# A change to a kernel

A Trainium2 kernel in Tile for eight cores. Each change is traced through the code before it is run; then its result is given, and at the end why.

## The inputs

The reference program's inputs, by name, type and shape, before any split over the cores:

~~~text
x: bfloat16 [2708, 128]
adj: bfloat16 [2708, 2708]
L0_gnn_Wq: bfloat16 [128, 128]
L0_gnn_bq: bfloat16 [128]
L0_gnn_Wk: bfloat16 [128, 128]
L0_gnn_bk: bfloat16 [128]
L0_gnn_Wv: bfloat16 [128, 128]
L0_gnn_bv: bfloat16 [128]
L0_gnn_Ws: bfloat16 [128, 128]
L0_gnn_bs: bfloat16 [128]
L0_gnn_Wb: bfloat16 [384, 1]
L1_gnn_msg_w: bfloat16 [128, 256]
L1_gnn_msg_b: bfloat16 [128]
L1_gnn_upd_w: bfloat16 [128, 256]
L1_gnn_upd_b: bfloat16 [128]
L1_gnn_ln_w: bfloat16 [128]
L1_gnn_ln_b: bfloat16 [128]
~~~

## The kernel

This version passes the check below.

~~~python
import numpy as np
import ml_dtypes
from concourse import mybir
import concourse.bass as bass
N = 2708
D = 128
NP = 8
R = 113
CS = 341
NT = NP * CS
NB = 11
G = NT // NB
GP = CS // NB
TT = 13
SL = TT * 128
KT = [(0, 5), (5, 9), (9, 13)]
GRP = [([0], 0, 5, 636), ([1, 2], 5, 13, 1020)]
BIG = -1e30
CAP = 2000.0
MAGIC = 1.5 * 2.0 ** 23
Alu = mybir.AluOpType
Act = mybir.ActivationFunctionType
AX = mybir.AxisListType
F32 = mybir.dt.float32
F16 = mybir.dt.float16
BF = mybir.dt.bfloat16
I32 = mybir.dt.int32
U32 = mybir.dt.uint32
U16 = mybir.dt.uint16
def input_shard_spec():
    return {}
def _consts():
    p = np.arange(128)
    b16 = np.zeros((128, 776), np.float32)
    b16[:, 0:128] = np.eye(128)
    b16[:, 128:256] = (p[:, None] < p[None, :])
    b16[:, 256:384] = (p[:, None] <= p[None, :])
    for h in range(4):
        b16[32 * h:32 * h + 32, 384 + 64 + h] = 1.0
    b16[:, 512 + 64:512 + 68] = BIG
    b16[:, 640:768] = (p[:, None] % 16 == p[None, :] % 16)
    b16[:, 768:776] = (p[:, None] // 16 == np.arange(8)[None, :])
    f32 = np.zeros((128, 204), np.float32)
    f32[:, 0:88] = np.tile((np.arange(NB) != 0).astype(np.float32), 8)[None, :]
    kk = np.concatenate([np.arange(b - a) for a, b in KT])
    f32[:, 88:101] = p[:, None] + 128 * kk[None, :]
    f32[:, 101:114] = f32[:, 88:101] + 0.5
    f32[:, 114] = p + 1
    f32[:, 115:203] = np.tile(np.arange(NB, dtype=np.int32), 8)[None, :].view(np.float32)
    ids = np.arange(8, dtype=np.float32).reshape(8, 1)
    return b16.astype(ml_dtypes.bfloat16), f32, ids
def pieces(a, b):
    return [(o, min(512, b - o)) for o in range(a, b, 512)]
def kernel(tc, ins, outs):
    nc = tc.nc
    V, S, P, PE, SY = nc.vector, nc.scalar, nc.gpsimd, nc.tensor, nc.sync
    out = outs[0]
    x, adj = ins["x"], ins["adj"]
    cb, cf, cid = _consts()
    db, df, did = (nc.inline_tensor(a, name=n) for a, n in ((cb, "cb"), (cf, "cf"), (cid, "cid")))
    with tc.sbuf_pool(name="w", bufs=1) as w, tc.sbuf_pool(name="wk", bufs=2) as wk, \
            tc.psum_pool(name="ps", bufs=1) as ps:
        def psum(tag, shape, dt=F32, bufs=1):
            return ps.tile(shape, dt, name=tag, tag=tag, bufs=bufs)
        bc = w.tile([128, 776], BF, name="bc")
        fc = w.tile([128, 204], F32, name="fc")
        xs = w.tile([128, 3, 1024], BF, name="xs")
        adjt = [w.tile([128, NT], BF, name=f"adjt{t}") for t in range(3)]
        xo = w.tile([128, 3, D], BF, name="xo")
        S.dma_start(out=bc[:], in_=db[:, :])
        P.memset(xs[64:96, 2, 512:1024], 0.0)
        P.memset(xo[96:128, :, :], 0.0)
        pid = SY.partition_id()
        SY.dma_start(out=adjt[0][0:R, 0:N], in_=adj[bass.DynSlice(pid, R, 24), :])
        SY.dma_start(out=xs[:, 0:2, :], in_=x[0:2048, :].rearrange("(t p q) f -> p t (q f)", t=2, q=8))
        SY.dma_start(out=adjt[1][0:R, 0:N], in_=adj[bass.DynSlice(pid + 8, R, 24), :])
        SY.dma_start(out=xs[0:82, 2, :], in_=x[2048:2704, :].rearrange("(p q) f -> p (q f)", q=8))
        SY.dma_start(out=xs[82:83, 2, 0:512], in_=x[2704:2708, :].rearrange("(p q) f -> p (q f)", q=4))
        S.dma_start(out=fc[:], in_=df[:, :])
        SY.dma_start(out=adjt[2][0:112, 0:N], in_=adj[bass.DynSlice(pid + 16, 112, 24), :])
        lastrow = pid % 4 + 2704
        SY.dma_start(out=adjt[2][112:113, 0:N], in_=adj[bass.DynSlice(lastrow, 1), :])
        for t in range(3):
            n = R if t < 2 else 112
            SY.dma_start(out=xo[0:n, t, :], in_=x[bass.DynSlice(pid + 8 * t, n, 24), :])
        SY.dma_start(out=xo[112:113, 2, :], in_=x[bass.DynSlice(lastrow, 1), :])
        Wq = w.tile([128, 2, D], BF, name="Wqs")
        Wk = w.tile([128, D], BF, name="Wk")
        Wv = w.tile([128, D], BF, name="Wv")
        brow = w.tile([1, 5, D], BF, name="brow")
        SY.dma_start(out=Wq[:, 0, :], in_=ins["L0_gnn_Wq"][:, :])
        SY.dma_start(out=Wq[:, 1, :], in_=ins["L0_gnn_Ws"][:, :])
        SY.dma_start(out=Wk[:], in_=ins["L0_gnn_Wk"][:, :])
        for k, nm in enumerate(["L0_gnn_bq", "L0_gnn_bs"]):
            SY.dma_start(out=brow[0:1, k, :], in_=ins[nm][:].rearrange("(o f) -> o f", o=1))
        bkc16 = w.tile([128, 1], BF, name="bkc16")
        SY.dma_start(out=bkc16[:], in_=ins["L0_gnn_bk"][:].rearrange("(f o) -> f o", o=1))
        SY.dma_start(out=Wv[:], in_=ins["L0_gnn_Wv"][:, :])
        SY.dma_start(out=brow[0:1, 2, :], in_=ins["L0_gnn_bv"][:].rearrange("(o f) -> o f", o=1))
        Wb3 = w.tile([128, 3, D], BF, name="Wb3")
        SY.dma_start(out=Wb3[:], in_=ins["L0_gnn_Wb"][:, :].rearrange("(k f) o -> (o k) f", k=3).partition_broadcast(128))
        mw = w.tile([128, 256], BF, name="mw")
        uw = w.tile([128, 256], BF, name="uw")
        SY.dma_start(out=mw[:], in_=ins["L1_gnn_msg_w"][:, :])
        SY.dma_start(out=uw[:], in_=ins["L1_gnn_upd_w"][:, :])
        for k, nm in ((3, "L1_gnn_msg_b"), (4, "L1_gnn_upd_b")):
            SY.dma_start(out=brow[0:1, k, :], in_=ins[nm][:].rearrange("(o f) -> o f", o=1))
        lnw = w.tile([128, 2, D], BF, name="lnw")
        SY.dma_start(out=lnw[:, 0, :], in_=ins["L1_gnn_ln_w"][:].partition_broadcast(128))
        SY.dma_start(out=lnw[:, 1, :], in_=ins["L1_gnn_ln_b"][:].partition_broadcast(128))
        pidc = w.tile([128, 1], F32, name="pidc")
        SY.dma_start(out=pidc[:], in_=did[bass.DynSlice(pid, 1), :].rearrange("a b -> (a b)").partition_broadcast(128))
        ident = bc[:, 0:128]
        tri = bc[:, 128:256]
        tri1 = bc[:, 256:384]
        bow = bc[:, 384:512]
        mkw = bc[:, 512:640]
        wrapm = bc[:, 640:768]
        blk = bc[:, 768:776]
        nfirst = fc[:, 0:88]
        ecol = fc[:, 88:101]
        ebias = fc[:, 101:114]
        rid = fc[:, 114:115]
        shf = fc[:, 115:203].bitcast(I32).rearrange("p (t b) -> p t b", b=NB)
        dum = w.tile([128, 512], BF, name="dum")
        V.memset(dum[:], 0.0)
        sm = ps.tile([128, 512], F32, name="sm")
        pk = ps.tile([128, 512], F32, name="pk")
        pdum = psum("pf", [128, 512], F32, 2)
        for _ in range(14):
            PE.matmul(pdum[:], dum[:, 0:128], dum[:], start=True, stop=True)
        S.preload_act_table_set("natural_log_exp_and_others")
        for t in range(3):
            V.memset(adjt[t][:, N:NT], 0.0)
        capt = w.tile([128, G], F16, name="capt")
        V.memset(capt[:], CAP - 40.0)
        magic = w.tile([128, 2], F32, name="magic")
        V.memset(magic[:, 0:1], MAGIC)
        V.memset(magic[:, 1:2], -MAGIC)
        onesb = w.tile([1, 128], BF, name="onesb")
        V.memset(onesb[:], 1.0)
        iE0 = w.tile([128, 640], F16, name="iE0")
        P.iota(iE0[:], [[1, 640]], base=0, channel_multiplier=0, allow_small_or_imprecise_dtypes=True)
        iE = w.tile([128, 640], F16, name="iE")
        V.tensor_scalar(iE[:], iE0[:], 0.5, None, Alu.add)
        xT = w.tile([128, NP, CS], BF, name="xT")
        P.memset(xT[:, :, 339:341], 0.0)
        xe = w.tile([128, SL, 1], BF, name="xe")
        for (_, k0, k1, gn) in GRP:
            P.memset(xe[:, k0 * 128 + gn:k1 * 128, :], 0.0)
        mhalf = w.tile([128, 1], F32, name="mhalf")
        P.memset(mhalf[:], -0.5)
        epsc = w.tile([128, 1], F32, name="epsc")
        P.memset(epsc[:], 1e-5)
        x1oT = w.tile([128, CS], BF, name="x1oT")
        P.memset(x1oT[:, 339:341], 0.0)
        x1c = w.tile([128, 3, 128], BF, name="x1c")
        P.memset(x1c[:, :, R:128], 0.0)
        st = [w.tile([128, 648], BF, name=f"st{t}") for t in range(3)]
        for t in range(3):
            E = (KT[t][1] - KT[t][0]) * 128
            P.memset(st[t][:, E:E + 1], 1.0)
        wsb = [w.tile([128, G + 1], F16, name=f"wsb{t}") for t in range(3)]
        R2 = [w.tile([128, G + 1], F16, name=f"R2{t}") for t in range(3)]
        for t in range(3):
            P.memset(wsb[t][:, 0:1], 0.0)
            P.memset(R2[t][:, 0:1], 0.0)
        sid = w.tile([128, NB + 1, 128], F16, name="sid")
        for b in range(NB):
            V.tensor_scalar(sid[:, b, :], ident, float(2048 + 2 ** b if b else 2048), None, Alu.mult)
        V.tensor_copy(sid[:, NB, :], ident)
        halfr = w.tile([1, 128 + G], F16, name="halfr")
        P.memset(halfr[0:1, 0:128], -1023.5)
        P.memset(halfr[0:1, 128:128 + G], 1.0)
        R3 = w.tile([128, 3, 2], F16, name="R3")
        idf = w.tile([128, 64], F32, name="idf")
        V.tensor_copy(idf[:], ident[:, 0:64])
        def table(q0):
            pt = psum("b2", [128, 4, 512], BF, 2)
            for q in range(4):
                for ct in range(3):
                    n = 128 if ct < 2 else 83
                    PE.transpose(pt[:, q, ct * 128:ct * 128 + n], xs[0:n, ct, (q0 + q) * 128:(q0 + q + 1) * 128],
                                 ident[0:n, 0:n])
            S.copy(xT[:, q0:q0 + 4, 0:339], pt[:, :, 0:339])
        ST = w.tile([128, SL], F16, name="ST")
        Sm = w.tile([128, TT, 128], BF, name="Sm")
        idxw = w.tile([128, TT * 8], U16, name="idxw")
        Gs = w.tile([128, TT], F32, name="Gs")
        V2 = w.tile([128, TT], F32, name="V2")
        bs = w.tile([128, TT], F32, name="bs")
        ro = w.tile([128, TT, 2], F32, name="ro")
        tot = w.tile([128, 3], F16, name="tot")
        offs = w.tile([128, 3, 2], F32, name="offs")
        R1 = [w.tile([128, 512], F16, name=f"R1{t}") for t in range(3)]
        mask = [w.tile([128, NT], BF, name=f"mask{t}") for t in range(3)]
        def pkv(t):
            return pk[:, (t % 2) * 256:(t % 2) * 256 + G]
        def words(t):
            V.tensor_scalar(mask[t][0:R, :], adjt[t][0:R, :], 0.0, None, Alu.not_equal)
            mv = mask[t][0:R, :].rearrange("p (c q) -> p q c", q=8)
            PE.matmul(pkv(t), halfr[0:1, 0:128], halfr[0:1, 128:128 + G], start=True, stop=False)
            for b in range(NB):
                PE.matmul(pkv(t), sid[0:R, b, :], mv[:, :, b::NB], start=False, stop=False)
            PE.matmul(pkv(t), sid[0:R, NB, :], mv[:, :, 0::NB], start=False, stop=True)
            mf = wk.tile([128, G], F32, name="mf")
            S.activation(mf[:], pkv(t), Act.Identity, bias=magic[:, 0:1], scale=1.0 / 2048)
            with nc.allow_low_precision(reason="counts are integers, exact up to the slot capacity"):
                S.activation(R2[t][:, 1:G + 1], mf[:], Act.Identity, bias=magic[:, 1:2], accum_out=tot[:, t:t + 1])
        def select(t):
            PE.matmul(sm[:, 2 * t:2 * t + 1], tri, tot[:, t:t + 1], start=True, stop=True)
            PE.matmul(sm[:, 2 * t + 1:2 * t + 2], tri1, tot[:, t:t + 1], start=True, stop=True)
            V.tensor_scalar(offs[:, t, :], sm[:, 2 * t:2 * t + 2], CAP, None, Alu.min)
            k0, k1 = KT[t]
            E = (k1 - k0) * 128
            cl = wk.tile([128, 640], F16, name="cl")
            V.tensor_scalar(cl[:, 0:E], iE[:, 0:E], offs[:, t, 0:1], offs[:, t, 1:2], Alu.max, Alu.min)
            V.tensor_tensor(ST[:, k0 * 128:k1 * 128], cl[:, 0:E], iE[:, 0:E], Alu.is_equal)
            S.copy(R1[t][:, 0:1], offs[:, t, 0:1])
            S.copy(R3[:, t, 1:2], offs[:, t, 0:1])
            V.tensor_tensor_scan(R1[t][:, 1:G], capt[:, 0:G - 1], R2[t][:, 1:G], offs[:, t, 0:1], Alu.min, Alu.add)
            V.scalar_tensor_tensor(wsb[t][:, 1:G + 1], pkv(t), 1.0 / 2048, R2[t][:, 1:G + 1], Alu.mult, Alu.subtract)
            V.tensor_tensor(R1[t][:, G:2 * G], wsb[t][:, 1:G + 1], wsb[t][:, 0:G], Alu.subtract)
            P.tensor_scalar(st[t][:, 0:E], iE0[:, 0:E], offs[:, t, 0:1], None, Alu.is_equal)
        def fetch(t, a, b):
            for k in range(a, b):
                lh = ST[:, k * 128:(k + 1) * 128]
                pf = psum("pf", [128, 512], F32, 2)
                PE.matmul(pf[:, 0:2 * G], lh, R1[t][:, 0:2 * G], start=True, stop=False)
                PE.matmul(pf[:, G:2 * G], lh, R2[t][:, 0:G], start=False, stop=True)
                sg = wk.tile([128, G], BF, name="sg", bufs=3)
                S.activation(sg[:], pf[:, 0:G], Act.Sign, bias=ebias[:, k:k + 1], scale=-1.0,
                             accum_out=Gs[:, k:k + 1])
                jk = wk.tile([128, G], BF, name="jk")
                V.scalar_tensor_tensor(jk[:], sg[:], 1.0, pf[:, G:2 * G], Alu.add, Alu.mult,
                                       accum_out=V2[:, k:k + 1])
        def rowof(t):
            k0, k1 = KT[t]
            for k in range(k0, k1):
                PE.matmul(sm[:, 8 + 2 * k:10 + 2 * k], ST[:, k * 128:(k + 1) * 128], R3[:, t, :], start=True, stop=True)
            V.tensor_copy(ro[:, k0:k1, :], sm[:, 8 + 2 * k0:8 + 2 * k1].rearrange("p (t c) -> p t c", c=2))
        def decode(grp):
            tiles, k0, k1, gn = grp
            T = k1 - k0
            sl = slice(k0, k1)
            Vi = wk.tile([128, 8], I32, name="Vi")
            V.tensor_scalar(Vi[:, 0:T], V2[:, sl], 1024.0, 1023.5, Alu.mult, Alu.add)
            kin = wk.tile([128, 8], F32, name="kin")
            V.tensor_tensor(kin[:, 0:T], ecol[:, sl], ro[:, sl, 1], Alu.subtract)
            cx = wk.tile([128, 8], I32, name="cx")
            V.tensor_scalar(cx[:, 0:T], Vi[:, 0:T], 11, None, Alu.arith_shift_right)
            bits = wk.tile([128, 8, NB], I32, name="bits")
            V.tensor_tensor(bits[:, 0:T, :], Vi[:, 0:T].unsqueeze(2).to_broadcast([128, T, NB]),
                            shf[:, 0:T, :], Alu.logical_shift_right)
            V.tensor_scalar(bits[:, 0:T, :], bits[:, 0:T, :], 1, None, Alu.bitwise_and)
            V.tensor_tensor(kin[:, 0:T], kin[:, 0:T], cx[:, 0:T], Alu.subtract)
            cb_ = wk.tile([128, 8, NB], F32, name="cb_")
            V.tensor_tensor_scan(cb_[:, 0:T, :].rearrange("p t b -> p (t b)"), nfirst[:, 0:T * NB],
                                 bits[:, 0:T, :].rearrange("p t b -> p (t b)"), 0.0, Alu.mult, Alu.add)
            V.tensor_tensor(cb_[:, 0:T, :], cb_[:, 0:T, :], kin[:, 0:T].unsqueeze(2).to_broadcast([128, T, NB]),
                            Alu.is_le)
            V.tensor_reduce(bs[:, sl], cb_[:, 0:T, :], AX.X, Alu.add)
            jf = wk.tile([128, 8], F16, name="jf")
            V.scalar_tensor_tensor(jf[:, 0:T], Gs[:, sl], NB * 0.5, bs[:, sl], Alu.mult, Alu.add)
            rw = wk.tile([128, 8, 8], F16, name="rw")
            V.tensor_tensor(rw[:, 0:T, :], jf[:, 0:T].unsqueeze(2).to_broadcast([128, T, 8]),
                            blk.unsqueeze(1).to_broadcast([128, T, 8]), Alu.mult)
            pw = sm[:, 40 + k0 * 8:40 + k1 * 8]
            PE.matmul(pw[:, 0:T * 8], wrapm, rw[:, 0:T, :].rearrange("p t q -> p (t q)"), start=True, stop=True)
            V.tensor_scalar(idxw[:, k0 * 8:k1 * 8], pw[:, 0:T * 8], float(NB * (G - 2) // 2), float(NT - 1),
                            Alu.add, Alu.min)
        def gather(grp, table):
            tiles, k0, k1, gn = grp
            P.indirect_copy(xe[:, k0 * 128:k0 * 128 + gn, :], table[:].rearrange("p q (c o) -> p (q c) o", o=1),
                            idxw[:, k0 * 8:k1 * 8], True)
        for t in range(3):
            P.tensor_copy(R3[:, t, 0:1], rid)
        Qs = w.tile([128, SL], F16, name="Qs")
        xoT = w.tile([128, 3, 128], BF, name="xoT")
        qs = w.tile([128, 3, D], F16, name="qs")
        xr = w.tile([128, 3, D], F32, name="xr")
        wT = w.tile([128, 4, D], BF, name="wT")
        def own():
            pt = psum("pf", [128, 1024], BF, 2)
            for t in range(3):
                PE.transpose(pt[:, t * 128:(t + 1) * 128], xo[:, t, :], ident)
            S.copy(xoT[:].rearrange("p t f -> p (t f)"), pt[:, 0:384])
        def queries():
            pq = psum("b2", [128, 4, 256], F32, 2)
            for t in range(3):
                PE.matmul(pq[:, t, :], xoT[:, t, :], Wq[:].rearrange("p a f -> p (a f)"), start=True, stop=False)
                PE.matmul(pq[:, t, :], onesb[:], brow[0:1, 0:2, :].rearrange("o a f -> o (a f)"), start=False, stop=True)
            S.copy(qs[:], pq[:, 0:3, 0:128])
            S.copy(xr[:], pq[:, 0:3, 128:256])
        def weights():
            pt = psum("pf", [128, 1024], BF, 2)
            for k in range(4):
                src = (mw if k < 2 else uw)[:, (k % 2) * 128:(k % 2) * 128 + 128]
                PE.transpose(pt[:, k * 128:(k + 1) * 128], src, ident)
            S.copy(wT[:].rearrange("p t f -> p (t f)"), pt[:, 0:512])
        bkc = w.tile([128, 1], F32, name="bkc")
        P.tensor_copy(bkc[:], bkc16[:])
        Qs = w.tile([128, SL], F16, name="Qs")
        def qedge(grp):
            tiles, k0, k1, gn = grp
            pq = psum("b2", [128, 1024], F32, 2)
            for t in tiles:
                a, b = KT[t]
                for (o, n) in pieces(a * 128, b * 128):
                    PE.matmul(pq[:, o - k0 * 128:o - k0 * 128 + n], qs[:, t, :], ST[:, o:o + n], start=True, stop=True)
            S.copy(Qs[:, k0 * 128:k1 * 128], pq[:, 0:(k1 - k0) * 128])
        brkA = w.tile([8, 640], F32, name="brkA")
        brkB = w.tile([64, 512], F32, name="brkB")
        def breaks(grp):
            tiles, k0, k1, gn = grp
            M, E, brk = (8, 640, brkA) if len(tiles) == 1 else (64, 512, brkB)
            pb = psum("b2", [128, 1024], F32, 2)
            for (o, n) in pieces(0, E):
                for i, t in enumerate(tiles):
                    lo = E - o - n + 1
                    PE.matmul(pb[0:M, o:o + n], mkw[:, 64 - 32 * i:64 - 32 * i + M], st[t][:, o:o + n],
                              start=(i == 0), stop=False)
                    PE.matmul(pb[0:M, o:o + n], mkw[:, 60 - 32 * i:60 - 32 * i + M], st[t][:, lo:lo + n][:, ::-1],
                              start=False, stop=(i == len(tiles) - 1))
            S.copy(brk[:], pb[0:M, 0:E])
        def onehot(grp):
            tiles, k0, k1, gn = grp
            for k in range(k0, k1):
                V.tensor_scalar(Sm[:, k, :], iE0[:, 1:129], ro[:, k, 0:1], None, Alu.is_equal)
        with tc.manual_schedule(engines={mybir.EngineType.PE}):
            words(0)
            table(0)
            select(0)
            table(4)
            words(1)
            fetch(0, 0, 2)
            select(1)
            fetch(0, 2, 5)
            rowof(0)
            words(2)
            decode(GRP[0])
            gather(GRP[0], xT)
            fetch(1, 5, 7)
            select(2)
            fetch(1, 7, 9)
            rowof(1)
            own()
            fetch(2, 9, 11)
            queries()
            fetch(2, 11, 13)
            rowof(2)
            qedge(GRP[0])
            breaks(GRP[0])
            decode(GRP[1])
            gather(GRP[1], xT)
            weights()
            onehot(GRP[0])
            qedge(GRP[1])
            breaks(GRP[1])
            onehot(GRP[1])
        nw13 = w.tile([128, D], F32, name="nw13")
        w23 = w.tile([128, D], F32, name="w23")
        nzx = w.tile([128, 3], F32, name="nzx")
        P.tensor_tensor(nw13[:], Wb3[:, 0, :], Wb3[:, 2, :], Alu.add)
        P.tensor_scalar(nw13[:], nw13[:], -1.0, None, Alu.mult)
        P.tensor_tensor(w23[:], Wb3[:, 2, :], Wb3[:, 1, :], Alu.subtract)
        jk2 = w.tile([128, 3, D], F32, name="jk2")
        for t in range(3):
            V.scalar_tensor_tensor(jk2[:, t, :], xr[:, t, :], 1.0, w23[:], Alu.mult, Alu.mult, accum_out=nzx[:, t:t + 1])
        x1 = w.tile([128, 3, D], F32, name="x1")
        x1b = w.tile([128, 3, D], BF, name="x1b")
        SC = float(1.0 / np.sqrt(32.0))
        mv0 = w.tile([128, 3, 2], F32, name="mv0")
        rs0 = w.tile([128, 3], F32, name="rs0")
        def layer0(grp):
            tiles, k0, k1, gn = grp
            nt, T = len(tiles), k1 - k0
            s0, s1 = k0 * 128, k1 * 128
            TK = T // nt
            M, E, brk = (8, 640, brkA) if nt == 1 else (64, 512, brkB)
            xeT = xe[:].rearrange("p e o -> p (e o)")
            pr = wk.tile([128, 1024], BF, name="pr")
            pkk = psum("b2", [128, 1024], F32, 2)
            for (o, n) in pieces(s0, s1):
                PE.matmul(pkk[:, o - s0:o - s0 + n], Wk[:], xeT[:, o:o + n], start=True, stop=True)
                V.scalar_tensor_tensor(pr[:, o - s0:o - s0 + n], pkk[:, o - s0:o - s0 + n], bkc[:], Qs[:, o:o + n],
                                       Alu.add, Alu.mult)
            pl = psum("b2", [128, 1024], F32, 2)
            for (o, n) in pieces(0, E):
                for i, t in enumerate(tiles):
                    pi = pr[:, i * 512:i * 512 + E]
                    lo = E - o - n
                    PE.matmul(pl[0:M, o:o + n], bow[:, 64 - 32 * i:64 - 32 * i + M], pi[:, o:o + n],
                              start=(i == 0), stop=False)
                    PE.matmul(pl[0:M, o:o + n], bow[:, 60 - 32 * i:60 - 32 * i + M], pi[:, lo:lo + n][:, ::-1],
                              start=False, stop=(i == nt - 1))
            fb = wk.tile([64, 640], F32, name="fb")
            V.tensor_tensor_scan(fb[0:M, 0:E], brk[:], pl[0:M, 0:E], BIG, Alu.add, Alu.max)
            ple = sm[:, 160 + 4 * k0:160 + 4 * k1]
            for k in range(T):
                PE.matmul(ple[:, 4 * k:4 * k + 4], pr[:, k * 128:(k + 1) * 128], bow[:, 64:68], start=True, stop=True)
            ls = wk.tile([128, 8, 4], F32, name="ls")
            S.copy(ls[:, 0:T, :], ple[:, 0:4 * T].rearrange("p (t h) -> p t h", h=4))
            fr = wk.tile([64, 640], F32, name="fr")
            S.copy(fr[0:M, 0:E], fb[0:M, 0:E][:, ::-1])
            pm = psum("pf", [128, 512], F32, 2)
            pmv = pm[:, 0:TK * 2 * M].rearrange("p (t a c) -> p t a c", a=2, c=M)
            for k in range(TK):
                PE.transpose(pmv[:, k, 0, :], fb[0:M, k * 128:(k + 1) * 128], idf[0:M, 0:M])
            for k in range(TK):
                PE.transpose(pmv[:, k, 1, :], fr[0:M, k * 128:(k + 1) * 128], idf[0:M, 0:M])
            d1 = wk.tile([128, 8, 4], F32, name="d1")
            for i in range(nt):
                sl = slice(i * TK, (i + 1) * TK)
                V.tensor_tensor(d1[:, sl, :], ls[:, sl, :], pmv[:, :, 0, 32 * i:32 * i + 4], Alu.subtract)
            for i in range(nt):
                sl = slice(i * TK, (i + 1) * TK)
                V.tensor_tensor(ls[:, sl, :], ls[:, sl, :], pmv[:, :, 1, 32 * i + 4:32 * i + 8], Alu.subtract)
            V.tensor_tensor(d1[:, 0:T, :], d1[:, 0:T, :], ls[:, 0:T, :], Alu.min)
            pv = wk.tile([128, 8, 132], BF, name="pv")
            S.activation(pv[:, 0:T, 128:132], d1[:, 0:T, :], Act.Exp, scale=SC)
            pvp = psum("b2", [128, 1024], F32, 2)
            for (o, n) in pieces(0, T * 128):
                a, nk = o // 128, n // 128
                PE.matmul(pvp[:, o:o + n].rearrange("p (t f) -> p t f", f=128), onesb[:],
                          brow[0:1, 2:3, :].to_broadcast([1, nk, D]), start=True, stop=False)
                for k in range(a, a + nk):
                    PE.matmul(pvp[:, k * 128:(k + 1) * 128], xeT[:, s0 + k * 128:s0 + (k + 1) * 128], Wv[:],
                              start=False, stop=(k == a + nk - 1))
                V.tensor_tensor(pv[:, a:a + nk, 0:128].rearrange("p t (h c) -> p t h c", h=4),
                                pvp[:, o:o + n].rearrange("p (t h c) -> p t h c", h=4, c=32),
                                pv[:, a:a + nk, 128:132].unsqueeze(3).to_broadcast([128, nk, 4, 32]), Alu.mult)
            pa = pk
            for i, t in enumerate(tiles):
                a, b = KT[t]
                for k in range(a, b):
                    PE.matmul(pa[:, i * 132:i * 132 + 132], Sm[:, k, :], pv[:, k - k0, :], start=(k == a), stop=(k == b - 1))
            t0 = tiles[0]
            ts = slice(t0, t0 + nt)
            pav = pa[:, 0:nt * 132].rearrange("p (t f) -> p t f", f=132)
            den = wk.tile([128, 2, 4], F32, name="den")
            V.tensor_scalar(den[:, 0:nt, :], pav[:, :, 128:132], 1e-30, None, Alu.max)
            V.reciprocal(den[:, 0:nt, :], den[:, 0:nt, :])
            ob = wk.tile([128, 2, D], F32, name="ob")
            z = wk.tile([128, 2], F32, name="z")
            for i in range(nt):
                V.tensor_tensor(ob[:, i, :].rearrange("p (c h) -> p h c", h=4),
                                pav[:, i, 0:128].rearrange("p (h c) -> p h c", h=4),
                                den[:, i, :].unsqueeze(2).to_broadcast([128, 4, 32]), Alu.mult)
            jk = wk.tile([128, 2, D], F32, name="jk3")
            for i in range(nt):
                V.scalar_tensor_tensor(jk[:, i, :], ob[:, i, :], 1.0, nw13[:], Alu.mult, Alu.mult, accum_out=z[:, i:i + 1])
            V.tensor_tensor(z[:, 0:nt], z[:, 0:nt], nzx[:, ts], Alu.add)
            V.tensor_scalar(z[:, 0:nt], z[:, 0:nt], 80.0, None, Alu.min)
            S.activation(z[:, 0:nt], z[:, 0:nt], Act.Exp)
            y = wk.tile([128, 2, D], F32, name="y")
            V.tensor_tensor(y[:, 0:nt, :], xr[:, ts, :], ob[:, 0:nt, :], Alu.subtract)
            V.tensor_tensor(ob[:, 0:nt, :], ob[:, 0:nt, :], xo[:, ts, :], Alu.add)
            V.tensor_scalar(z[:, 0:nt], z[:, 0:nt], 1.0, None, Alu.add)
            V.reciprocal(z[:, 0:nt], z[:, 0:nt])
            for i in range(nt):
                V.scalar_tensor_tensor(y[:, i, :], y[:, i, :], z[:, i:i + 1], ob[:, i, :], Alu.mult, Alu.add)
            st6 = wk.tile([128, 2, 6], F32, name="st6")
            for i in range(nt):
                V.bn_stats(st6[:, i, :], y[:, i, :])
            for i in range(nt):
                V.bn_aggr(mv0[:, t0 + i, :], st6[:, i, :])
            S.activation(rs0[:, ts], mv0[:, ts, 1], Act.Ln, bias=epsc[:])
            S.activation(rs0[:, ts], rs0[:, ts], Act.Exp, scale=-0.5)
            for i, t in enumerate(tiles):
                V.tensor_scalar(x1b[:, t, :], y[:, i, :], mv0[:, t, 0:1], rs0[:, t:t + 1], Alu.subtract, Alu.mult)
            pt = psum("pf", [128, 1024], BF, 2)
            for i, t in enumerate(tiles):
                PE.transpose(pt[:, i * 128:(i + 1) * 128], x1b[:, t, :], ident)
            S.copy(x1oT[:, 0:339].rearrange("p (r t) -> p t r", t=3)[:, ts, :],
                   pt[:, 0:nt * 128].rearrange("p (t r) -> p t r", r=128)[:, :, 0:R])
            for i, t in enumerate(tiles):
                V.tensor_scalar(x1[:, t, :], y[:, i, :], mv0[:, t, 0:1], rs0[:, t:t + 1], Alu.subtract, Alu.mult)
        layer0(GRP[0])
        layer0(GRP[1])
        x1T = w.tile([128, NP, CS], BF, name="x1T")
        with tc.collective(replica_groups=[list(range(8))], shared_outs=[x1T[:]], sems=1) as cc:
            (recv,) = cc.sems
            cc.remote_dma_broadcast_einops(x1T[:], x1oT[:], remote_sem=recv, repeat="R p f -> S p R f")
            cc.wait_inc(recv, 16, acquire=[x1T[:]])
        gi = w.tile([128, TT], I32, name="gi")
        V.tensor_scalar(gi[:], Gs[:], 0.5, float(G // 2 - 1), Alu.mult, Alu.add)
        pj = w.tile([128, TT], I32, name="pj")
        V.tensor_scalar(pj[:], gi[:], 1058.0, None, Alu.mult)
        V.tensor_scalar(pj[:], pj[:], 15, None, Alu.arith_shift_right)
        cj = w.tile([128, TT], F32, name="cj")
        V.scalar_tensor_tensor(cj[:], pj[:], -float(GP), gi[:], Alu.mult, Alu.add)
        V.scalar_tensor_tensor(cj[:], cj[:], float(NB), bs[:], Alu.mult, Alu.add)
        V.scalar_tensor_tensor(cj[:], cj[:], 8.0, pj[:], Alu.mult, Alu.add)
        V.tensor_scalar(cj[:], cj[:], float(N - 1), None, Alu.min)
        ir = w.tile([128, TT], F32, name="ir")
        V.tensor_scalar(ir[:], ro[:, :, 0], 24.0, pidc[:], Alu.mult, Alu.add)
        for t in range(3):
            a, b = KT[t]
            V.tensor_scalar(ir[:, a:b], ir[:, a:b], float(8 * t - 24), 0.0, Alu.add, Alu.max)
        V.tensor_scalar(ir[:], ir[:], float(N - 1), None, Alu.min)
        fi = w.tile([128, TT], U32, name="fi")
        V.scalar_tensor_tensor(fi[:], ir[:], float(N), cj[:], Alu.mult, Alu.add)
        ae = w.tile([128, TT], BF, name="ae")
        for k in range(TT):
            P.indirect_dma_start(out=ae[:, k:k + 1], out_offset=None,
                                 in_=adj[:, :].rearrange("a b -> (a b)").rearrange("(a o) -> a o", o=1),
                                 in_offset=bass.IndirectOffsetOnAxis(ap=fi[:, k:k + 1], axis=0))
        Sa = w.tile([128, TT, 128], BF, name="Sa")
        aef = w.tile([128, TT], F32, name="aef")
        for (_, k0, k1, gn) in GRP:
            V.tensor_copy(aef[:, k0:k1], ae[:, k0:k1])
            for k in range(k0, k1):
                V.tensor_scalar(Sa[:, k, :], Sm[:, k, :], aef[:, k:k + 1], None, Alu.mult)
        ss = w.tile([128, 3, D], F16, name="ss")
        yo = w.tile([128, 3, D], BF, name="yo")
        x1p = w.tile([128, 3, D], F32, name="x1p")
        V.tensor_copy(x1c[:, :, 0:R], x1oT[:, 0:339].rearrange("p (r t) -> p t r", t=3))
        pmb = psum("pf", [128, 512], F32, 2)
        for t in range(3):
            PE.matmul(pmb[:, t * 128:(t + 1) * 128], x1c[:, t, :], wT[:, 0, :], start=True, stop=False)
            PE.matmul(pmb[:, t * 128:(t + 1) * 128], onesb[:], brow[0:1, 3, :], start=False, stop=True)
        S.copy(ss[:].rearrange("p t f -> p (t f)"), pmb[:, 0:384])
        V.tensor_tensor(x1p[:], x1[:], lnw[:, 1:2, :].to_broadcast([128, 3, D]), Alu.add)
        mv1 = w.tile([128, 3, 2, 2], F32, name="mv1")
        rs1 = w.tile([128, 3, 2], F32, name="rs1")
        def norm(src, i, t, c):
            st6 = wk.tile([128, 6], F32, name="st61")
            V.bn_stats(st6[:], src)
            V.bn_aggr(mv1[:, t, c, :], st6[:])
            tmp = wk.tile([128, 1], F32, name="ve")
            V.tensor_scalar(tmp[:], mv1[:, t, c, 1:2], 1e-5, None, Alu.add)
            P.tensor_tensor(rs1[:, t, c:c + 1], tmp[:], mhalf[:], Alu.pow)
        def layer1(grp):
            tiles, k0, k1, gn = grp
            nt, T = len(tiles), k1 - k0
            s0, s1 = k0 * 128, k1 * 128
            xeT = xe[:].rearrange("p e o -> p (e o)")
            g = wk.tile([128, 8, D], BF, name="g")
            ph = psum("b2", [128, 1024], F32, 2)
            for t in tiles:
                for k in range(*KT[t]):
                    c = slice(k * 128, (k + 1) * 128)
                    PE.matmul(ph[:, (k - k0) * 128:(k - k0 + 1) * 128], ST[:, c], ss[:, t, :], start=True, stop=False)
                    PE.matmul(ph[:, (k - k0) * 128:(k - k0 + 1) * 128], xeT[:, c], wT[:, 1, :], start=False, stop=True)
            for (o, n) in pieces(0, T * 128):
                S.activation(g[:].rearrange("p t f -> p (t f)")[:, o:o + n], ph[:, o:o + n], Act.Gelu)
            for i, t in enumerate(tiles):
                a, b = KT[t]
                pg = psum("pf", [128, 512], F32, 2)
                for k in range(a, b):
                    PE.matmul(pg[:, 0:128], g[:, k - k0, :], Sa[:, k, :], start=(k == a), stop=(k == b - 1))
                ag = wk.tile([128, 128], BF, name="ag")
                V.tensor_copy(ag[:], pg[:, 0:128])
                pu = pk[:, t * 128:(t + 1) * 128]
                PE.matmul(pu[:, 0:128], x1c[:, t, :], wT[:, 2, :], start=True, stop=False)
                PE.matmul(pu[:, 0:128], onesb[:], brow[0:1, 4, :], start=False, stop=False)
                PE.matmul(pu[:, 0:128], ag[:], wT[:, 3, :], start=False, stop=True)
                h = wk.tile([128, D], F32, name="h")
                S.activation(h[:], pu[:, 0:128], Act.Gelu)
                V.tensor_tensor(h[:], h[:], x1[:, t, :], Alu.add)
                norm(h[:], i, t, 0)
                V.scalar_tensor_tensor(h[:], h[:], mv1[:, t, 0, 0:1], lnw[:, 0, :], Alu.subtract, Alu.mult)
                V.scalar_tensor_tensor(h[:], h[:], rs1[:, t, 0:1], x1p[:, t, :], Alu.mult, Alu.add)
                norm(h[:], i, t, 1)
                V.tensor_scalar(yo[:, t, :], h[:], mv1[:, t, 1, 0:1], rs1[:, t, 1:2], Alu.subtract, Alu.mult)
        gather(GRP[1], x1T)
        gather(GRP[0], x1T)
        layer1(GRP[1])
        layer1(GRP[0])
        ev = w.tile([R, 3, NP, D], BF, name="ev")
        with tc.collective(replica_groups=[list(range(8))], shared_outs=[ev[:]], sems=1) as cc:
            (recv,) = cc.sems
            cc.remote_dma_broadcast_einops(ev[:], yo[0:R], remote_sem=recv, repeat="R p t f -> S p t R f")
            cc.wait_inc(recv, 16, acquire=[ev[:]])
        SY.dma_start(out=out[0:2688, :].rearrange("(r t q) c -> r (t q c)", t=3, q=8),
                     in_=ev[0:112].rearrange("p t q f -> p (t q f)"))
        SY.dma_start(out=out[2688:2708, :].rearrange("(o a) c -> o (a c)", o=1),
                     in_=ev[112:113].rearrange("p t q f -> p (t q f)")[:, 0:20 * D])
~~~

## The check

Each version is built for the chip and then run in the instruction-level simulator with its race detector on. The run must end, and the outputs must be finite and agree with the reference within bounds. A version can fail by a data race, a semaphore race, a deadlock, NaN or inf, wrong values, a read of memory that it has not written, or a refusal by the build. The simulator fills memory that was never written with NaN and refuses most reads of bytes that still belong to an earlier tile. Tile gives a tile its slot at its first write; tiles of one tag take their slots in the order in which the code first writes them, while other ready work may be reordered; a deadlock over slots is found when the kernel is built.

## Change 1, to the kernel above

~~~diff
--- before.py
+++ after.py
@@ -12,6 +12,7 @@
 G = NT // NB
 GP = CS // NB
 TT = 13
+NPS = 6
 SL = TT * 128
 KT = [(0, 5), (5, 9), (9, 13)]
 GRP = [([0], 0, 5, 636), ([1, 2], 5, 13, 1020)]
@@ -34,7 +35,7 @@
     b16 = np.zeros((128, 776), np.float32)
     b16[:, 0:128] = np.eye(128)
     b16[:, 128:256] = (p[:, None] < p[None, :])
-    b16[:, 256:384] = (p[:, None] <= p[None, :])
+    b16[:, 256:384] = -0.5 * (1.0 * (p[:, None] < p[None, :]) + (p[:, None] <= p[None, :]))
     for h in range(4):
         b16[32 * h:32 * h + 32, 384 + 64 + h] = 1.0
     b16[:, 512 + 64:512 + 68] = BIG
@@ -72,14 +73,14 @@
         P.memset(xo[96:128, :, :], 0.0)
         pid = SY.partition_id()
         SY.dma_start(out=adjt[0][0:R, 0:N], in_=adj[bass.DynSlice(pid, R, 24), :])
-        SY.dma_start(out=xs[:, 0:2, :], in_=x[0:2048, :].rearrange("(t p q) f -> p t (q f)", t=2, q=8))
         SY.dma_start(out=adjt[1][0:R, 0:N], in_=adj[bass.DynSlice(pid + 8, R, 24), :])
-        SY.dma_start(out=xs[0:82, 2, :], in_=x[2048:2704, :].rearrange("(p q) f -> p (q f)", q=8))
-        SY.dma_start(out=xs[82:83, 2, 0:512], in_=x[2704:2708, :].rearrange("(p q) f -> p (q f)", q=4))
         S.dma_start(out=fc[:], in_=df[:, :])
         SY.dma_start(out=adjt[2][0:112, 0:N], in_=adj[bass.DynSlice(pid + 16, 112, 24), :])
         lastrow = pid % 4 + 2704
         SY.dma_start(out=adjt[2][112:113, 0:N], in_=adj[bass.DynSlice(lastrow, 1), :])
+        SY.dma_start(out=xs[0:82, 2, :], in_=x[2048:2704, :].rearrange("(p q) f -> p (q f)", q=8))
+        SY.dma_start(out=xs[82:83, 2, 0:512], in_=x[2704:2708, :].rearrange("(p q) f -> p (q f)", q=4))
+        SY.dma_start(out=xs[:, 0:2, :], in_=x[0:2048, :].rearrange("(t p q) f -> p t (q f)", t=2, q=8))
         for t in range(3):
             n = R if t < 2 else 112
             SY.dma_start(out=xo[0:n, t, :], in_=x[bass.DynSlice(pid + 8 * t, n, 24), :])
@@ -126,7 +127,7 @@
         V.memset(dum[:], 0.0)
         sm = ps.tile([128, 512], F32, name="sm")
         pk = ps.tile([128, 512], F32, name="pk")
-        pdum = psum("pf", [128, 512], F32, 2)
+        pdum = psum("pf", [128, 512], F32, NPS)
         for _ in range(14):
             PE.matmul(pdum[:], dum[:, 0:128], dum[:], start=True, stop=True)
         S.preload_act_table_set("natural_log_exp_and_others")
@@ -176,13 +177,13 @@
         idf = w.tile([128, 64], F32, name="idf")
         V.tensor_copy(idf[:], ident[:, 0:64])
         def table(q0):
-            pt = psum("b2", [128, 4, 512], BF, 2)
-            for q in range(4):
+            pt = psum("pf", [128, 2, 512], BF, NPS)
+            for q in range(2):
                 for ct in range(3):
                     n = 128 if ct < 2 else 83
                     PE.transpose(pt[:, q, ct * 128:ct * 128 + n], xs[0:n, ct, (q0 + q) * 128:(q0 + q + 1) * 128],
                                  ident[0:n, 0:n])
-            S.copy(xT[:, q0:q0 + 4, 0:339], pt[:, :, 0:339])
+            S.copy(xT[:, q0:q0 + 2, 0:339], pt[:, :, 0:339])
         ST = w.tile([128, SL], F16, name="ST")
         Sm = w.tile([128, TT, 128], BF, name="Sm")
         idxw = w.tile([128, TT * 8], U16, name="idxw")
@@ -191,13 +192,14 @@
         bs = w.tile([128, TT], F32, name="bs")
         ro = w.tile([128, TT, 2], F32, name="ro")
         tot = w.tile([128, 3], F16, name="tot")
-        offs = w.tile([128, 3, 2], F32, name="offs")
+        offs = w.tile([128, 3, 3], F32, name="offs")
         R1 = [w.tile([128, 512], F16, name=f"R1{t}") for t in range(3)]
         mask = [w.tile([128, NT], BF, name=f"mask{t}") for t in range(3)]
         def pkv(t):
-            return pk[:, (t % 2) * 256:(t % 2) * 256 + G]
+            return sm[:, 256:256 + G] if t == 2 else pk[:, t * 256:t * 256 + G]
+        def masks(t):
+            V.tensor_scalar(mask[t][0:R, :], adjt[t][0:R, :], 0.0, None, Alu.not_equal)
         def words(t):
-            V.tensor_scalar(mask[t][0:R, :], adjt[t][0:R, :], 0.0, None, Alu.not_equal)
             mv = mask[t][0:R, :].rearrange("p (c q) -> p q c", q=8)
             PE.matmul(pkv(t), halfr[0:1, 0:128], halfr[0:1, 128:128 + G], start=True, stop=False)
             for b in range(NB):
@@ -207,25 +209,28 @@
             S.activation(mf[:], pkv(t), Act.Identity, bias=magic[:, 0:1], scale=1.0 / 2048)
             with nc.allow_low_precision(reason="counts are integers, exact up to the slot capacity"):
                 S.activation(R2[t][:, 1:G + 1], mf[:], Act.Identity, bias=magic[:, 1:2], accum_out=tot[:, t:t + 1])
-        def select(t):
+        def prefix(t):
             PE.matmul(sm[:, 2 * t:2 * t + 1], tri, tot[:, t:t + 1], start=True, stop=True)
             PE.matmul(sm[:, 2 * t + 1:2 * t + 2], tri1, tot[:, t:t + 1], start=True, stop=True)
-            V.tensor_scalar(offs[:, t, :], sm[:, 2 * t:2 * t + 2], CAP, None, Alu.min)
+        def select(t):
             k0, k1 = KT[t]
             E = (k1 - k0) * 128
+            V.tensor_scalar(offs[:, t, 0:2], sm[:, 2 * t:2 * t + 2], CAP, -CAP, Alu.min, Alu.max)
+            V.tensor_scalar(offs[:, t, 2:3], tot[:, t:t + 1], 0.5, None, Alu.mult)
             cl = wk.tile([128, 640], F16, name="cl")
-            V.tensor_scalar(cl[:, 0:E], iE[:, 0:E], offs[:, t, 0:1], offs[:, t, 1:2], Alu.max, Alu.min)
-            V.tensor_tensor(ST[:, k0 * 128:k1 * 128], cl[:, 0:E], iE[:, 0:E], Alu.is_equal)
+            S.activation(cl[:, 0:E], iE[:, 0:E], Act.Abs, bias=offs[:, t, 1:2])
             S.copy(R1[t][:, 0:1], offs[:, t, 0:1])
             S.copy(R3[:, t, 1:2], offs[:, t, 0:1])
             V.tensor_tensor_scan(R1[t][:, 1:G], capt[:, 0:G - 1], R2[t][:, 1:G], offs[:, t, 0:1], Alu.min, Alu.add)
+            V.tensor_scalar(ST[:, k0 * 128:k1 * 128], cl[:, 0:E], offs[:, t, 2:3], None, Alu.is_lt)
+            P.tensor_scalar(st[t][:, 0:E], iE0[:, 0:E], offs[:, t, 0:1], None, Alu.is_equal)
+        def diffs(t):
             V.scalar_tensor_tensor(wsb[t][:, 1:G + 1], pkv(t), 1.0 / 2048, R2[t][:, 1:G + 1], Alu.mult, Alu.subtract)
             V.tensor_tensor(R1[t][:, G:2 * G], wsb[t][:, 1:G + 1], wsb[t][:, 0:G], Alu.subtract)
-            P.tensor_scalar(st[t][:, 0:E], iE0[:, 0:E], offs[:, t, 0:1], None, Alu.is_equal)
         def fetch(t, a, b):
             for k in range(a, b):
                 lh = ST[:, k * 128:(k + 1) * 128]
-                pf = psum("pf", [128, 512], F32, 2)
+                pf = psum("pf", [128, 512], F32, NPS)
                 PE.matmul(pf[:, 0:2 * G], lh, R1[t][:, 0:2 * G], start=True, stop=False)
                 PE.matmul(pf[:, G:2 * G], lh, R2[t][:, 0:G], start=False, stop=True)
                 sg = wk.tile([128, G], BF, name="sg", bufs=3)
@@ -281,83 +286,89 @@
         xr = w.tile([128, 3, D], F32, name="xr")
         wT = w.tile([128, 4, D], BF, name="wT")
         def own():
-            pt = psum("pf", [128, 1024], BF, 2)
+            pt = psum("pf", [128, 1024], BF, NPS)
             for t in range(3):
                 PE.transpose(pt[:, t * 128:(t + 1) * 128], xo[:, t, :], ident)
             S.copy(xoT[:].rearrange("p t f -> p (t f)"), pt[:, 0:384])
         def queries():
-            pq = psum("b2", [128, 4, 256], F32, 2)
-            for t in range(3):
-                PE.matmul(pq[:, t, :], xoT[:, t, :], Wq[:].rearrange("p a f -> p (a f)"), start=True, stop=False)
-                PE.matmul(pq[:, t, :], onesb[:], brow[0:1, 0:2, :].rearrange("o a f -> o (a f)"), start=False, stop=True)
-            S.copy(qs[:], pq[:, 0:3, 0:128])
-            S.copy(xr[:], pq[:, 0:3, 128:256])
+            for a, dst in ((0, qs), (1, xr)):
+                pq = psum("pf", [128, 4, 128], F32, NPS)
+                PE.matmul(pq[:, 0:3, :], onesb[:], brow[0:1, a:a + 1, :].to_broadcast([1, 3, D]), start=True, stop=False)
+                for t in range(3):
+                    PE.matmul(pq[:, t, :], xoT[:, t, :], Wq[:, a, :], start=False, stop=(t == 2))
+                S.copy(dst[:], pq[:, 0:3, :])
         def weights():
-            pt = psum("pf", [128, 1024], BF, 2)
+            pt = psum("pf", [128, 1024], BF, NPS)
             for k in range(4):
                 src = (mw if k < 2 else uw)[:, (k % 2) * 128:(k % 2) * 128 + 128]
                 PE.transpose(pt[:, k * 128:(k + 1) * 128], src, ident)
             S.copy(wT[:].rearrange("p t f -> p (t f)"), pt[:, 0:512])
-        bkc = w.tile([128, 1], F32, name="bkc")
-        P.tensor_copy(bkc[:], bkc16[:])
         Qs = w.tile([128, SL], F16, name="Qs")
         def qedge(grp):
             tiles, k0, k1, gn = grp
-            pq = psum("b2", [128, 1024], F32, 2)
             for t in tiles:
                 a, b = KT[t]
                 for (o, n) in pieces(a * 128, b * 128):
-                    PE.matmul(pq[:, o - k0 * 128:o - k0 * 128 + n], qs[:, t, :], ST[:, o:o + n], start=True, stop=True)
-            S.copy(Qs[:, k0 * 128:k1 * 128], pq[:, 0:(k1 - k0) * 128])
+                    pq = psum("pf", [128, 512], F32, NPS)
+                    PE.matmul(pq[:, 0:n], qs[:, t, :], ST[:, o:o + n], start=True, stop=True)
+                    S.copy(Qs[:, o:o + n], pq[:, 0:n])
         brkA = w.tile([8, 640], F32, name="brkA")
         brkB = w.tile([64, 512], F32, name="brkB")
         def breaks(grp):
             tiles, k0, k1, gn = grp
             M, E, brk = (8, 640, brkA) if len(tiles) == 1 else (64, 512, brkB)
-            pb = psum("b2", [128, 1024], F32, 2)
             for (o, n) in pieces(0, E):
+                pb = psum("pf", [128, 512], F32, NPS)
                 for i, t in enumerate(tiles):
                     lo = E - o - n + 1
-                    PE.matmul(pb[0:M, o:o + n], mkw[:, 64 - 32 * i:64 - 32 * i + M], st[t][:, o:o + n],
+                    PE.matmul(pb[0:M, 0:n], mkw[:, 64 - 32 * i:64 - 32 * i + M], st[t][:, o:o + n],
                               start=(i == 0), stop=False)
-                    PE.matmul(pb[0:M, o:o + n], mkw[:, 60 - 32 * i:60 - 32 * i + M], st[t][:, lo:lo + n][:, ::-1],
+                    PE.matmul(pb[0:M, 0:n], mkw[:, 60 - 32 * i:60 - 32 * i + M], st[t][:, lo:lo + n][:, ::-1],
                               start=False, stop=(i == len(tiles) - 1))
-            S.copy(brk[:], pb[0:M, 0:E])
+                S.copy(brk[:, o:o + n], pb[0:M, 0:n])
         def onehot(grp):
             tiles, k0, k1, gn = grp
             for k in range(k0, k1):
                 V.tensor_scalar(Sm[:, k, :], iE0[:, 1:129], ro[:, k, 0:1], None, Alu.is_equal)
-        with tc.manual_schedule(engines={mybir.EngineType.PE}):
+        with tc.manual_schedule(engines={mybir.EngineType.PE, mybir.EngineType.DVE}):
+            masks(0)
             words(0)
-            table(0)
+            masks(1)
+            words(1)
+            prefix(0)
+            masks(2)
+            words(2)
+            for q0 in range(0, NP, 2):
+                table(q0)
+            diffs(0)
             select(0)
-            table(4)
-            words(1)
-            fetch(0, 0, 2)
+            prefix(1)
+            diffs(1)
             select(1)
-            fetch(0, 2, 5)
+            fetch(0, 0, 5)
             rowof(0)
-            words(2)
+            prefix(2)
             decode(GRP[0])
             gather(GRP[0], xT)
-            fetch(1, 5, 7)
+            diffs(2)
             select(2)
-            fetch(1, 7, 9)
+            fetch(1, 5, 9)
             rowof(1)
             own()
-            fetch(2, 9, 11)
+            fetch(2, 9, 13)
+            rowof(2)
             queries()
-            fetch(2, 11, 13)
-            rowof(2)
-            qedge(GRP[0])
-            breaks(GRP[0])
             decode(GRP[1])
             gather(GRP[1], xT)
-            weights()
-            onehot(GRP[0])
-            qedge(GRP[1])
-            breaks(GRP[1])
-            onehot(GRP[1])
+        bkc = w.tile([128, 1], F32, name="bkc")
+        P.tensor_copy(bkc[:], bkc16[:])
+        qedge(GRP[0])
+        breaks(GRP[0])
+        onehot(GRP[0])
+        weights()
+        qedge(GRP[1])
+        breaks(GRP[1])
+        onehot(GRP[1])
         nw13 = w.tile([128, D], F32, name="nw13")
         w23 = w.tile([128, D], F32, name="w23")
         nzx = w.tile([128, 3], F32, name="nzx")
@@ -380,22 +391,24 @@
             M, E, brk = (8, 640, brkA) if nt == 1 else (64, 512, brkB)
             xeT = xe[:].rearrange("p e o -> p (e o)")
             pr = wk.tile([128, 1024], BF, name="pr")
-            pkk = psum("b2", [128, 1024], F32, 2)
             for (o, n) in pieces(s0, s1):
-                PE.matmul(pkk[:, o - s0:o - s0 + n], Wk[:], xeT[:, o:o + n], start=True, stop=True)
-                V.scalar_tensor_tensor(pr[:, o - s0:o - s0 + n], pkk[:, o - s0:o - s0 + n], bkc[:], Qs[:, o:o + n],
+                pkk = psum("pf", [128, 512], F32, NPS)
+                PE.matmul(pkk[:, 0:n], Wk[:], xeT[:, o:o + n], start=True, stop=True)
+                V.scalar_tensor_tensor(pr[:, o - s0:o - s0 + n], pkk[:, 0:n], bkc[:], Qs[:, o:o + n],
                                        Alu.add, Alu.mult)
-            pl = psum("b2", [128, 1024], F32, 2)
+            fb = wk.tile([64, 640], F32, name="fb")
+            prev = BIG
             for (o, n) in pieces(0, E):
+                pl = psum("pf", [128, 512], F32, NPS)
                 for i, t in enumerate(tiles):
                     pi = pr[:, i * 512:i * 512 + E]
                     lo = E - o - n
-                    PE.matmul(pl[0:M, o:o + n], bow[:, 64 - 32 * i:64 - 32 * i + M], pi[:, o:o + n],
+                    PE.matmul(pl[0:M, 0:n], bow[:, 64 - 32 * i:64 - 32 * i + M], pi[:, o:o + n],
                               start=(i == 0), stop=False)
-                    PE.matmul(pl[0:M, o:o + n], bow[:, 60 - 32 * i:60 - 32 * i + M], pi[:, lo:lo + n][:, ::-1],
+                    PE.matmul(pl[0:M, 0:n], bow[:, 60 - 32 * i:60 - 32 * i + M], pi[:, lo:lo + n][:, ::-1],
                               start=False, stop=(i == nt - 1))
-            fb = wk.tile([64, 640], F32, name="fb")
-            V.tensor_tensor_scan(fb[0:M, 0:E], brk[:], pl[0:M, 0:E], BIG, Alu.add, Alu.max)
+                V.tensor_tensor_scan(fb[0:M, o:o + n], brk[:, o:o + n], pl[0:M, 0:n], prev, Alu.add, Alu.max)
+                prev = fb[0:M, o + n - 1:o + n]
             ple = sm[:, 160 + 4 * k0:160 + 4 * k1]
             for k in range(T):
                 PE.matmul(ple[:, 4 * k:4 * k + 4], pr[:, k * 128:(k + 1) * 128], bow[:, 64:68], start=True, stop=True)
@@ -403,7 +416,7 @@
             S.copy(ls[:, 0:T, :], ple[:, 0:4 * T].rearrange("p (t h) -> p t h", h=4))
             fr = wk.tile([64, 640], F32, name="fr")
             S.copy(fr[0:M, 0:E], fb[0:M, 0:E][:, ::-1])
-            pm = psum("pf", [128, 512], F32, 2)
+            pm = psum("pf", [128, 512], F32, NPS)
             pmv = pm[:, 0:TK * 2 * M].rearrange("p (t a c) -> p t a c", a=2, c=M)
             for k in range(TK):
                 PE.transpose(pmv[:, k, 0, :], fb[0:M, k * 128:(k + 1) * 128], idf[0:M, 0:M])
@@ -419,16 +432,16 @@
             V.tensor_tensor(d1[:, 0:T, :], d1[:, 0:T, :], ls[:, 0:T, :], Alu.min)
             pv = wk.tile([128, 8, 132], BF, name="pv")
             S.activation(pv[:, 0:T, 128:132], d1[:, 0:T, :], Act.Exp, scale=SC)
-            pvp = psum("b2", [128, 1024], F32, 2)
             for (o, n) in pieces(0, T * 128):
+                pvp = psum("pf", [128, 512], F32, NPS)
                 a, nk = o // 128, n // 128
-                PE.matmul(pvp[:, o:o + n].rearrange("p (t f) -> p t f", f=128), onesb[:],
+                PE.matmul(pvp[:, 0:n].rearrange("p (t f) -> p t f", f=128), onesb[:],
                           brow[0:1, 2:3, :].to_broadcast([1, nk, D]), start=True, stop=False)
                 for k in range(a, a + nk):
-                    PE.matmul(pvp[:, k * 128:(k + 1) * 128], xeT[:, s0 + k * 128:s0 + (k + 1) * 128], Wv[:],
+                    PE.matmul(pvp[:, (k - a) * 128:(k - a + 1) * 128], xeT[:, s0 + k * 128:s0 + (k + 1) * 128], Wv[:],
                               start=False, stop=(k == a + nk - 1))
                 V.tensor_tensor(pv[:, a:a + nk, 0:128].rearrange("p t (h c) -> p t h c", h=4),
-                                pvp[:, o:o + n].rearrange("p (t h c) -> p t h c", h=4, c=32),
+                                pvp[:, 0:n].rearrange("p (t h c) -> p t h c", h=4, c=32),
                                 pv[:, a:a + nk, 128:132].unsqueeze(3).to_broadcast([128, nk, 4, 32]), Alu.mult)
             pa = pk
             for i, t in enumerate(tiles):
@@ -469,7 +482,7 @@
             S.activation(rs0[:, ts], rs0[:, ts], Act.Exp, scale=-0.5)
             for i, t in enumerate(tiles):
                 V.tensor_scalar(x1b[:, t, :], y[:, i, :], mv0[:, t, 0:1], rs0[:, t:t + 1], Alu.subtract, Alu.mult)
-            pt = psum("pf", [128, 1024], BF, 2)
+            pt = psum("pf", [128, 1024], BF, NPS)
             for i, t in enumerate(tiles):
                 PE.transpose(pt[:, i * 128:(i + 1) * 128], x1b[:, t, :], ident)
             S.copy(x1oT[:, 0:339].rearrange("p (r t) -> p t r", t=3)[:, ts, :],
@@ -516,7 +529,7 @@
         yo = w.tile([128, 3, D], BF, name="yo")
         x1p = w.tile([128, 3, D], F32, name="x1p")
         V.tensor_copy(x1c[:, :, 0:R], x1oT[:, 0:339].rearrange("p (r t) -> p t r", t=3))
-        pmb = psum("pf", [128, 512], F32, 2)
+        pmb = psum("pf", [128, 512], F32, NPS)
         for t in range(3):
             PE.matmul(pmb[:, t * 128:(t + 1) * 128], x1c[:, t, :], wT[:, 0, :], start=True, stop=False)
             PE.matmul(pmb[:, t * 128:(t + 1) * 128], onesb[:], brow[0:1, 3, :], start=False, stop=True)
@@ -537,17 +550,18 @@
             s0, s1 = k0 * 128, k1 * 128
             xeT = xe[:].rearrange("p e o -> p (e o)")
             g = wk.tile([128, 8, D], BF, name="g")
-            ph = psum("b2", [128, 1024], F32, 2)
             for t in tiles:
-                for k in range(*KT[t]):
-                    c = slice(k * 128, (k + 1) * 128)
-                    PE.matmul(ph[:, (k - k0) * 128:(k - k0 + 1) * 128], ST[:, c], ss[:, t, :], start=True, stop=False)
-                    PE.matmul(ph[:, (k - k0) * 128:(k - k0 + 1) * 128], xeT[:, c], wT[:, 1, :], start=False, stop=True)
-            for (o, n) in pieces(0, T * 128):
-                S.activation(g[:].rearrange("p t f -> p (t f)")[:, o:o + n], ph[:, o:o + n], Act.Gelu)
+                for (o, n) in pieces(KT[t][0] * 128, KT[t][1] * 128):
+                    ph = psum("pf", [128, 512], F32, NPS)
+                    for k in range(o // 128, (o + n) // 128):
+                        c = slice(k * 128, (k + 1) * 128)
+                        d = slice(k * 128 - o, k * 128 - o + 128)
+                        PE.matmul(ph[:, d], ST[:, c], ss[:, t, :], start=True, stop=False)
+                        PE.matmul(ph[:, d], xeT[:, c], wT[:, 1, :], start=False, stop=True)
+                    S.activation(g[:].rearrange("p t f -> p (t f)")[:, o - s0:o - s0 + n], ph[:, 0:n], Act.Gelu)
             for i, t in enumerate(tiles):
                 a, b = KT[t]
-                pg = psum("pf", [128, 512], F32, 2)
+                pg = psum("pf", [128, 512], F32, NPS)
                 for k in range(a, b):
                     PE.matmul(pg[:, 0:128], g[:, k - k0, :], Sa[:, k, :], start=(k == a), stop=(k == b - 1))
                 ag = wk.tile([128, 128], BF, name="ag")
~~~

### Trace

1. Inventory in diff order.
   - `NPS = 6`: slots of tag `pf`.
   - `_consts`: block 256:384 of `bc` (`tri1`) gets new values.
   - DMA order: the `xs` loads move behind the `adjt` loads.
   - `pdum` and `table`: `pf`, two q per tile instead of four.
   - `offs`: third column. `pkv(2)`: moves to `sm[:, 256:504]`.
   - `words`/`select` split into `masks`, `words`, `prefix`, `select`, `diffs`; new window test with `Act.Abs` and `Alu.is_lt`.
   - `queries`, `qedge`, `breaks`, and in `layer0`/`layer1` the tiles `pkk`, `pl`, `pvp`, `ph`: tag `b2` becomes one-bank `pf` pieces; the scan is chained by `prev`.
   - Manual schedule: DVE added, order changed, tail taken outside; `bkc` moved.

2. PSUM space. `sm` and `pk` are [128,512] F32, 2 KiB and one bank each. Each `pf` tile is at most 2 KiB: `[128,2,512]` BF is 2048 bytes, `[128,4,128]` F32 is 2048. Every `b2` call is replaced. 2 + 6 = 8 banks, exactly the eight that the Trainium skill gives.

3. New window test. `tri1[p,q]` is -1 for p<q, -0.5 for p==q, else 0, all exact in BF. The second matmul of `prefix` gives -(start + tot/2). `cl` = |e + 0.5 - start - tot/2|, and `is_lt` tot/2 holds for e = start..start+tot-1. With start=10, tot=3: mid 11.5; e=10 gives 1.0 < 1.5, e=12 gives 1.0, e=13 gives 2.0, e=9 gives 2.0. With tot=0 no value is below 0, so rows 113..127 stay empty: their words are -1023.5, which rounds to count 0. Does F16 lose anything? Values are multiples of 0.5, exact below 1024; larger ones round but still exceed tot/2 for any row that fits the window. `tri1` has no other reader. The clamp `CAP, -CAP, min, max` keeps start non-negative and bounds -mid. Same selection as before.

4. Operands there. `offs[:, t, 0:2]` takes two `sm` columns; `offs[:, t, 2:3]` takes F16 `tot`. Both are written before `Act.Abs` reads bias column 1 and `is_lt` reads column 2. Abs is a cheap function present in every table set by the Trainium skill, so the preloaded set has it. `cl` is F16 in SBUF, ACT writes it and DVE reads it; `bufs=2` with three uses frees slot 0 after ST of t=0.

5. `sm` sharing. Columns in use: prefix 0:6, rowof 8:34, decode 40:144, `ple` 160:212, `pkv(2)` 256:504. Disjoint. The suspicion is that a `start=True` in this bank clears bits inside the open group of `words(2)`. PE order is manual: prefix(0), then the 13 matmuls of words(2) consecutively, then tables, then prefix(1). Nothing enters the bank while the group is open. Later starts clear bits but not data, so `diffs(2)` reads intact words. `words(0)` and `words(1)` in `pk` likewise run one after the other.

6. Bank collisions on `sm` and `pk`. ACT reads `pkv(2)`, DVE reads `sm` in `select` and `rowof`, PE writes prefixes. These are accesses to one tile, and Tile serializes same-bank pairs of different engines within a tensor. That closes it even where the columns differ.

7. R1 contents. `fetch` reads `R1[t][:, 0:2G]`: column 0 from `S.copy`, 1:248 from the scan, 248:496 from `diffs`. `diffs(0)`, `diffs(1)` and `diffs(2)` each precede the matching fetch. `wsb[:, 0:1]` and `R2[:, 0:1]` keep their memsets. For t=0, `pk[:, 0:248]` is not rewritten before `diffs(0)`; words(2) no longer touches `pk`.

8. Manual orders and deadlock. DVE: masks 0,1,2, diffs/select 0, diffs/select 1, jk 0..4, ro, decode, diffs/select 2, and so on. PE: words 0,1, prefix 0, words 2, tables, prefix 1, fetch 0..4, rowof, prefix 2, decode, fetch 5..8. Both are subsequences of the same code order, so each wait points backwards. Could DVE hold PE? prefix(1) needs `tot[:,1]` from ACT only; prefix(2) needs `tot[:,2]` from ACT. The decode matmul needs `rw` from DVE, whose predecessors need only earlier PE work. For `pf`, the seventh tile waits for the first, whose accesses come earlier in code. No cycle.

9. `table`: q0 = 0, 2, 4, 6; at 6 it reads `xs` columns 768:1024. Per q it fills 0:339 and the copy reads `pt[:, :, 0:339]`. The 83-wide transpose has an odd count; the zeroed half-word is column 339, never read. `P.memset(xs[64:96, 2, ...])` still precedes the reordered `xs` DMA in code, so the overlap stays ordered.

10. `queries`: bias matmul over 3×128 = 384 columns with start, then three accumulations into 128 columns each, bits set, stop at t=2. Layout [128,3,128] matches `qs` and `xr`. Wq slice `a` matches brow row `a`.

11. Pieces. `qedge` t=0: (0,512), (512,128); t=1: (640,512). `breaks` E=640: o=0 gives lo=129, range to 641, within 648 with column 640 set to 1.0; o=512 gives lo=1. `brk` halves are both written before the scan. `pkk` GRP[1]: (640,512), (1152,512) into `pr` at 0 and 512. `pvp`: second piece a=4, nk=1, local index 0. `ph` t=2: o=1152, g offset 512.

12. Scan chain. First piece starts at BIG; the second takes `fb[0:M, 511:512]`, an F32 [M,1] pointer of the kind that the earlier scan already gives with `offs`. DVE read-after-write needs a wait by the Trainium skill; both accesses go through tile `fb`, so Tile emits it. The recurrence continues unchanged.

13. Moved code. `bkc` is written before `layer0` reads it; `Qs`, `brk`, `Sm`, `wT` are still written before their readers. `xe`, collectives and `out` are untouched. `offs` grows 12 bytes.

14. Weighing: no fault followed from the lines. The riskiest access is `pkv(2)` inside `sm`, closed by the manual PE order with `prefix(0)` before and `prefix(1)` after `words(2)`, and by same-bank serialization. Remaining doubt lies in how the builder takes DVE in the manual schedule. The forecast is a pass.

Verdict before the run: it passes the check (chance of passing: 79 in 100).

### Result

The version passed the check.

## Why change 1 passed

A near version read memory that it had not written, or went out of bounds:

~~~text
concourse.bass_interp.WorkerFailure: Worker process crashed during simulation: 1 (exit code 1), 2 (exit code 1), 3 (exit code 1), 4 (exit code 1), 5 (exit code 1), 6 (exit code 1), 7 (exit code 1), 8 (exit code 1)
Worker 1 raised RuntimeError: Attempt to read data for sbuf tensor xT_187 (id: 29) accessed memory that's partially uninitialized
(The other workers' errors are in this exception's `raised`, and on stderr.)
~~~

From that version to this one (the hunks that bear on the fault; 13 others are left out):

~~~diff
--- before.py
+++ after.py
@@ -177,11 +178,11 @@
         V.tensor_copy(idf[:], ident[:, 0:64])
         def table(q0):
-            pt = psum("b2", [128, 4, 512], BF, 2)
-            for q in range(4):
+            pt = psum("pf", [128, 2, 512], BF, NPS)
+            for q in range(2):
                 for ct in range(3):
                     n = 128 if ct < 2 else 83
                     PE.transpose(pt[:, q, ct * 128:ct * 128 + n], xs[0:n, ct, (q0 + q) * 128:(q0 + q + 1) * 128],
                                  ident[0:n, 0:n])
-            S.copy(xT[:, q0:q0 + 4, 0:339], pt[:, :, 0:339])
+            S.copy(xT[:, q0:q0 + 2, 0:339], pt[:, :, 0:339])
         ST = w.tile([128, SL], F16, name="ST")
         Sm = w.tile([128, TT, 128], BF, name="Sm")
@@ -338,4 +339,6 @@
             masks(2)
             words(2)
+            for q0 in range(0, NP, 2):
+                table(q0)
             diffs(0)
             select(0)
@@ -348,6 +351,4 @@
             decode(GRP[0])
             gather(GRP[0], xT)
-            table(0)
-            table(4)
             diffs(2)
             select(2)
~~~

The near version broke on the order of `table(...)` and `gather(GRP[0], xT)`. `gather` passes the whole of `table[:]` to `P.indirect_copy`, so every byte of `xT` must be written by then. Two writers exist: `P.memset(xT[:, :, 339:341], 0.0)` for the padding and `S.copy(xT[:, q0:q0 + 2, 0:339], pt[:, :, 0:339])` for the data.

In the near version `table(0)` and `table(4)` stood directly after `gather(GRP[0], xT)`. The dependencies follow the order in which the code traces the accesses, so the gather could wait only for the memset. The later copies are ordered behind it as overwrites. The message fits: `xT_187` was "partially uninitialized", since only columns 339:341 held data. It names the buffer but not the reader; `xT` is read only by the two gathers over it, and the first is the one that stands before the table calls.

In the passing version `for q0 in range(0, NP, 2): table(q0)` stands after `words(2)` and before `diffs(0)`, well ahead of the gather. With q0 = 0, 2, 4, 6 and two q per call, all 8 q are written. Columns 0:339 and 339:341 together make `CS` = 341.

The rule comes from the message (this read, which took in never-written bytes, is refused) and from the code's order. Nothing here was run on a chip.

The trace in hindsight. The forecast was right. Step 9, with the order listed in step 5, comes nearest to the deciding point: four table calls cover `xT` and stand before `prefix(1)`. Neither step says that `gather` reads all of `xT` and must follow them, so the risk which the near version met was closed only by implication.

Step 3 is false in "keeps start non-negative": `CAP, -CAP, Alu.min, Alu.max` bounds both columns to -2000 through 2000. Start is non-negative because it is a sum of counts; the selection argument stands without those words.

The result settles the doubt of step 14 about how the builder takes DVE in the manual schedule: it builds and ends. Step 8 rested on that reading too. Its words that `prefix(1)` needs `tot[:,1]` "from ACT only" leave out the serialization of step 6: `prefix(1)` writes the bank of `sm` that `select(0)` reads on DVE earlier in the code, so it waits for DVE as well. That wait also points backwards, so the conclusion of no cycle stands.

To carry over. When calls that fill a table are moved in a Tile schedule, check that every call writing it stands in the code before the first gather that reads the whole table; a memset of its padding does not cover the rest.
